# Cross-attention with layer norm, followed by a capacity-limited top-two expert layer

A Trainium2 kernel in Tile, and a series of changes to it. Each change is traced through the code, then its result is given.

The attention part walks through 128 units, each one batch, one group of four heads and one block of 128 queries. Iteration n scores and softens units[n+1], turns weight matrices of units[n] and units[n-1], and multiplies units[n-2] by the values. Heads 0 and 1 are turned by DMAs into `laid_p` and 32×32 VectorE transposes; heads 2 and 3 go through TensorE transposes into the PSUM tag `pt` and a ScalarE copy. The PSUM pools fill all eight banks, and Tile derives waits from data and from the slots of each tag, while `with tc.manual_schedule():` encloses the loop. The second part selects tokens per expert, gathers their rows, runs the two expert layers and scatters the results.

## The inputs

The reference program's inputs, by name, type and shape:

~~~text
x: float32 [8, 512, 512]
ctx_1024: float32 [8, 512, 512]
g_xattn: float32 [1]
g_ffn: float32 [1]
L0_xattn_Wq: float32 [512, 512]
L0_xattn_bq: float32 [512]
L0_xattn_Wk: float32 [512, 512]
L0_xattn_bk: float32 [512]
L0_xattn_Wv: float32 [512, 512]
L0_xattn_bv: float32 [512]
L0_xattn_Wo: float32 [512, 512]
L0_xattn_bo: float32 [512]
L0_ffn_Wr: float32 [512, 8]
L0_ffn_br: float32 [8]
L0_ffn_W1: float32 [8, 512, 2048]
L0_ffn_b1: float32 [8, 2048]
L0_ffn_W2: float32 [8, 2048, 512]
L0_ffn_b2: float32 [8, 512]
~~~

## The kernel

This version passes the check below. Parts that the changes do not touch are left out, as marked.

~~~python
from contextlib import ExitStack
import concourse.bass as bass
import concourse.tile as tile
from concourse import mybir
from concourse.masks import make_identity
from concourse._compat import with_exitstack
F32 = mybir.dt.float32
BF16 = mybir.dt.bfloat16
I32 = mybir.dt.int32
AF = mybir.ActivationFunctionType
ALU = mybir.AluOpType
AX = mybir.AxisListType
PSUM = bass.MemoryType.PSUM
DRAM = bass.MemoryType.DRAM
P = 128
B, S, D = 8, 512, 512
NH, HD = 16, 32
QH = P // HD
VH = 2
DC = D // P
TT = S // P
NT = B * TT
E, HID = 8, 2048
HC = HID // P
CAP = 615
CH = 308
C2 = 2 * CH
NST = 5
COLS = [min(P, C2 - s * P) for s in range(NST)]
BL = 32
LB = [c // DC for c in COLS]
ROWS = [P, P, P, P, 112]
SPARE = NST * P
EPS = 1e-5
SCALE = 1.0 / float(HD) ** 0.5
BITS = 30
LEVEL = 3
NC = (1 << LEVEL) - 1
NONE = 1024
@with_exitstack
def gated_block(ctx: ExitStack, tc: tile.TileContext, a: dict, out: bass.AP):
    nc = tc.nc
    const = ctx.enter_context(tc.tile_pool(name="const", bufs=1))
    keep = ctx.enter_context(tc.tile_pool(name="keep", bufs=1))
    dram = ctx.enter_context(tc.tile_pool(name="dram", bufs=1, space=DRAM))
    ident = const.tile([P, P], F32, name="ident")
    make_identity(nc, ident)
    nhalf = const.tile([P, 1], F32, name="nhalf")
    nc.gpsimd.memset(nhalf, -0.5)
    def rows_of(ap, n, name):
        t = const.tile([P, n], F32, name=name)
        nc.sync.dma_start(out=t, in_=ap.partition_broadcast(P))
        return t
    logits = keep.tile([P, NT, E], F32, name="logits")
    probs_e = keep.tile([P, NT, E], F32, name="probs_e")
    gate = keep.tile([P, NT, E], F32, name="gate")
    xn_rows = dram.tile([B * S + SPARE, D + E], F32, name="xn_rows")
# ... lines 58 to 61 left out
    br_c = const.tile([P, 1], F32, name="br_c")
    wr = const.tile([P, DC, HD], F32, name="wr")
    for t in (br_c, wr):
        nc.gpsimd.memset(t, 0.0)
    def iota(name, shape, pattern, base=0, per_row=0, dt=F32):
        t = const.tile(shape, dt, name=name)
        nc.gpsimd.iota(
            t, pattern, base=base, channel_multiplier=per_row, allow_small_or_imprecise_dtypes=True
        )
        return t
# ... lines 72 to 80 left out
    behind = const.tile([P, P], BF16, name="behind")
    nc.vector.tensor_tensor(behind, at_r, at_c, ALU.is_ge)
    nc.vector.tensor_scalar(behind, behind, -1.0, None, ALU.mult)
    all_p = const.tile([P, P], BF16, name="all_p")
    nc.gpsimd.memset(all_p, 1.0)
    ones = const.tile([P, NT], F32, name="ones")
    nc.gpsimd.memset(ones, 1.0)
    steps = iota("steps", [P, NC], [[1, NC]], base=1, dt=I32)
    none = const.tile([P, D + E], F32, name="none")
    nc.gpsimd.memset(none, 0.0)
    def late_loads():
        for j in range(TT):
            nc.sync.dma_start(out=br_c[j * HD : j * HD + E, :], in_=a["br"].rearrange("(e o) -> e o", o=1))
        nc.sync.dma_start(out=wr[:, :, :E], in_=a["Wr"].rearrange("(c p) e -> p c e", p=P))
        for s in range(NST):
            r = slice(B * S + s * P, B * S + (s + 1) * P)
            nc.sync.dma_start(out=xn_rows[r, :], in_=none)
            nc.sync.dma_start(out=out[r, :], in_=none[:, :D])
    chosen = {}
    def choose_max(pool, b):
        mx = pool.tile([P, TT], F32, tag="mx", name="mx")
        lg = logits[:, b * TT : (b + 1) * TT, :]
        nc.vector.tensor_reduce(mx, lg, AX.X, ALU.max)
        pr = probs_e[:, b * TT : (b + 1) * TT, :]
        nc.vector.tensor_tensor(pr, lg, mx.unsqueeze(2).to_broadcast([P, TT, E]), ALU.subtract)
    def choose_exp(b):
        pr = probs_e[:, b * TT : (b + 1) * TT, :]
        nc.scalar.activation(pr, pr, AF.Exp)
    def choose_probs(pool, b):
        pr = probs_e[:, b * TT : (b + 1) * TT, :]
        sm = pool.tile([P, TT], F32, tag="sm", name="sm")
        nc.vector.tensor_reduce(sm, pr, AX.X, ALU.add)
        nc.vector.reciprocal(sm, sm)
        nc.vector.tensor_tensor(pr, pr, sm.unsqueeze(2).to_broadcast([P, TT, E]), ALU.mult)
        weight = pool.tile([P, TT, E], F32, tag="weight", name="weight")
        nc.gpsimd.tensor_scalar(weight, pr, tg_f, None, ALU.mult)
        nc.sync.dma_start(
            out=xn_rows[b * S : (b + 1) * S, D:].rearrange("(j p) e -> p j e", p=P), in_=weight
        )
    def choose_largest(pool, b, k):
        shape = [P, TT, E]
        p = probs_e[:, b * TT : (b + 1) * TT, :]
        if k:
            rest = pool.tile(shape, F32, tag="rest", name="rest")
            nc.vector.scalar_tensor_tensor(rest, chosen[b, 0], -2.0, p, ALU.mult, ALU.add)
            p = rest
        m = pool.tile([P, TT], F32, tag="m", name="m")
        nc.vector.tensor_reduce(m, p, AX.X, ALU.max)
        oh = chosen[b, k] = pool.tile(shape, F32, tag=f"oh{k}", name=f"oh{k}")
        nc.vector.tensor_tensor(oh, p, m.unsqueeze(2).to_broadcast(shape), ALU.is_equal)
        nc.vector.scalar_tensor_tensor(
            oh, oh, -float(E), e_m8.unsqueeze(1).to_broadcast(shape), ALU.mult, ALU.add
        )
        nc.vector.tensor_reduce(m, oh, AX.X, ALU.min)
        nc.vector.tensor_tensor(
            oh, e_m16.unsqueeze(1).to_broadcast(shape), m.unsqueeze(2).to_broadcast(shape), ALU.is_equal
        )
    def choose_gates(b):
        oh0, oh1 = chosen.pop((b, 0)), chosen.pop((b, 1))
        g = gate[:, b * TT : (b + 1) * TT, :]
        nc.vector.tensor_tensor(oh0, oh0, oh1, ALU.add)
        nc.vector.tensor_tensor(g, probs_e[:, b * TT : (b + 1) * TT, :], oh0, ALU.mult)
        nc.vector.scalar_tensor_tensor(g, oh0, -1.0, g, ALU.add, ALU.add)
    with ExitStack() as at:
        wts = at.enter_context(tc.tile_pool(name="wts", bufs=1))
        acts = at.enter_context(tc.tile_pool(name="acts", bufs=2))
        probs = at.enter_context(tc.tile_pool(name="probs", bufs=2))
        small = at.enter_context(tc.tile_pool(name="small", bufs=4))
        ps_s = at.enter_context(tc.tile_pool(name="ps_s", bufs=2, space=PSUM))
        ps_t = at.enter_context(tc.tile_pool(name="ps_t", bufs=2, space=PSUM))
        ps_p = at.enter_context(tc.tile_pool(name="ps_p", bufs=1, space=PSUM))
        ps_o = at.enter_context(tc.tile_pool(name="ps_o", bufs=1, space=PSUM))
        x_in, ctx_t, xn_t, q_t, k_t, v_s, o_t = {}, {}, {}, {}, {}, {}, {}
        w = {}
        def load_w(n, first=0, end=D):
            if first == 0:
                w[n] = wts.tile([P, DC, D], F32, name=f"w{n}")
            o = slice(first, end)
            nc.sync.dma_start(
                out=w[n][:, :, o], in_=a[f"W{n}_t"][:, o].rearrange("(c p) o -> p c o", p=P)
            )
        def load_ctx(b, parts=1):
            ctx_t[b] = acts.tile([P, DC, S], F32, tag="ctx_t", name=f"ctx_t{b}")
            src = a["ctx_t"][b].rearrange("(c p) s -> p c s", p=P)
            n = DC // parts
            for i in range(parts):
                r = slice(i * n, (i + 1) * n)
                nc.sync.dma_start(out=ctx_t[b][:, r, :], in_=src[:, r, :])
        def load_x(b, j, use):
            t = acts.tile([P, D], F32, tag=f"x_{use}", name=f"x_{use}", bufs=2 + 2 * use)
            nc.sync.dma_start(out=t, in_=a["x"][b, j * P : (j + 1) * P, :])
            x_in[use, b, j] = t
        def load_bias(n):
            t = wts.tile([P, DC], F32, name=f"b{n}")
            nc.sync.dma_start(out=t, in_=a[f"b{n}_t"])
            return t
        stat = {}
        def norm_stats(key, src):
            mv = small.tile([P, 2], F32, name="mv")
            st = small.tile([P, 6], F32, name="bnst")
            nc.vector.bn_stats(st, src)
            nc.vector.bn_aggr(mv, st)
            rstd = small.tile([P, 1], F32, name="rstd")
            nc.vector.tensor_scalar(rstd, mv[:, 1:2], EPS, None, ALU.add)
            nc.gpsimd.tensor_tensor(rstd, rstd, nhalf, ALU.pow)
            stat[key] = (src, mv, rstd)
        def norm_apply(key):
            src, mv, rstd = stat.pop(key)
            xn = probs.tile([P, D], F32, tag="xn", name="xn", bufs=3)
            nc.vector.tensor_scalar(xn, src, mv[:, 0:1], rstd, ALU.subtract, ALU.mult)
            return xn
        def turned(src):
            pt = ps_t.tile([P, DC, P], F32, tag="pt", name="pt")
            for c in range(DC):
                nc.tensor.transpose(pt[:, c, :], src[:, c * P : (c + 1) * P], ident)
            return pt
        rows_n = {}
        def ln1_stats(b, j):
            norm_stats((1, b, j), x_in.pop((1, b, j)))
        def ln1_apply(b, j):
            rows_n[1, b, j] = norm_apply((1, b, j))
        def ln1_turn(b, j):
            if j == 0:
                xn_t[b] = acts.tile([P, DC, S], F32, tag="xn_t", name=f"xn_t{b}")
            pt = turned(rows_n.pop((1, b, j)))
            nc.scalar.copy(xn_t[b][:, :, j * P : (j + 1) * P], pt)
        def ln2_stats(b, j):
            norm_stats((2, b, j), x_in[2, b, j])
        def ln2_apply(b, j):
            t = b * TT + j
            xn = norm_apply((2, b, j))
            nc.sync.dma_start(out=out[t * P : (t + 1) * P, :], in_=x_in.pop((2, b, j)))
            nc.sync.dma_start(out=xn_rows[t * P : (t + 1) * P, :D], in_=xn)
            rows_n[2, b, j] = xn
        def ln2_turn(b, j):
            if j == 0:
                rows_n[3, b] = probs.tile([P, DC, TT, P], F32, tag="xn2_t", name="xn2_t", bufs=1)
            pt = turned(rows_n.pop((2, b, j)))
            nc.scalar.copy(rows_n[3, b][:, :, j, :], pt)
        def route(b):
            xt = rows_n.pop((3, b))
            pl = ps_t.tile([P, S], F32, tag="pt", name="pl")[:, :P]
            for c in range(DC):
                for j in range(TT):
                    nc.tensor.matmul(
                        pl[j * HD : (j + 1) * HD, :],
                        lhsT=wr[:, c, :],
                        rhs=xt[:, c, j, :],
                        start=(c == 0),
                        stop=(c == DC - 1),
                    )
            lt = small.tile([P, P], F32, name="lt", bufs=1)
            nc.scalar.activation(lt, pl, AF.Identity, bias=br_c)
            rows_n[4, b] = lt
        def route_turn(b):
            pl = ps_t.tile([P, S], F32, tag="pt", name="pl_t")[:, :P]
            nc.tensor.transpose(pl, rows_n.pop((4, b)), ident)
            nc.vector.tensor_copy(
                logits[:, b * TT : (b + 1) * TT, :], pl.rearrange("p (j e) -> p j e", j=TT)[:, :, :E]
            )
        def group(lhs, rhs, ps=None):
            if ps is None:
                ps = ps_p.tile([P, S], F32, tag="pj", name="pj")
            for ic in range(DC):
                nc.tensor.matmul(ps, lhsT=lhs(ic), rhs=rhs(ic), start=(ic == 0), stop=(ic == DC - 1))
            return ps
        def cols(i):
            return slice(i * P, (i + 1) * P)
        def proj_q(b, c, ps=None):
            ps = group(lambda ic: w["q"][:, ic, cols(c)], lambda ic: xn_t[b][:, ic, :], ps)
            q_t[b, c] = acts.tile([P, S], F32, tag="q_t", name="q_t")
            nc.scalar.activation(
                q_t[b, c].rearrange("p (t j q) -> p t q j", t=TT, q=DC),
                ps.rearrange("p (t q j) -> p t q j", t=TT, q=DC),
                AF.Identity,
                bias=bq[:, c : c + 1],
                scale=SCALE,
            )
        def proj_k(b, c, ps=None):
            ps = group(lambda ic: w["k"][:, ic, cols(c)], lambda ic: ctx_t[b][:, ic, :], ps)
            k_t[b, c] = acts.tile([P, S], F32, tag="k_t", name="k_t")
            nc.scalar.activation(
                k_t[b, c].rearrange("p (g c i) -> p c g i", g=DC, c=DC),
                ps.rearrange("p (c g i) -> p c g i", g=DC, c=DC),
                AF.Identity,
                bias=bk[:, c : c + 1],
            )
        def proj_v(b, j, ps=None):
            if j == 0:
                v_s[b] = acts.tile([P, TT, D], F32, tag="v_s", name=f"v_s{b}")
            ps = group(lambda ic: ctx_t[b][:, ic, cols(j)], lambda ic: w["v"][:, ic, :], ps)
            nc.vector.tensor_tensor(v_s[b][:, j, :], ps, bv_b, ALU.add)
        def add_bo(b, j):
            x = x_in[2, b, j]
            nc.gpsimd.tensor_tensor(x, x, bo_b, ALU.add)
        def proj_o(b, j, ps=None):
            x = x_in[2, b, j]
            ps = group(lambda ic: o_t[b][:, ic, cols(j)], lambda ic: w["o"][:, ic, :], ps)
            nc.vector.scalar_tensor_tensor(x, ps, tg_x, x, ALU.mult, ALU.add)
        p_sb, laid_p, p_t, sums, values = {}, {}, {}, {}, {}
        def scores(u):
            b, c, qc = u
            if qc == 0:
                sums[b, c] = small.tile([P, TT, QH], F32, name="sums", bufs=2)
            ps = [ps_s.tile([P, 2, S], F32, tag="s", name="s") for _ in range(2)]
            for i in range(QH):
                r = slice(i * HD, (i + 1) * HD)
                nc.tensor.matmul(
                    ps[i // 2][:, i % 2, :],
                    lhsT=q_t[b, c][r, cols(qc)],
                    rhs=k_t[b, c][r, :],
                    start=True,
                    stop=True,
                )
            nm = small.tile([P, QH], F32, name="nm")
            for i in range(2):
                nc.vector.tensor_reduce(nm[:, 2 * i : 2 * i + 2], ps[i], AX.X, ALU.max, negate=True)
            return ps, nm
        def soften(u, ps, nm):
            b, c, qc = u
            pr = probs.tile([P, DC, VH, P], F32, tag="pr", name="pr")
            for i in range(QH):
                to, of = pr[:, :, i, :] if i < VH else None, ps[i // 2][:, i % 2, :]
                if i < VH:
                    of = of.rearrange("p (g k) -> p g k", g=DC)
                else:
                    p_sb[u, i] = probs.tile([P, S], F32, tag=f"pr{i}", name=f"pr{i}")
                    to = p_sb[u, i].rearrange("p (c g k) -> p g c k", c=DC, g=DC)
                    of = of.rearrange("p (g c k) -> p g c k", c=DC, g=DC)
                nc.scalar.activation(
                    to, of, AF.Exp, bias=nm[:, i : i + 1], accum_out=sums[b, c][:, qc, i : i + 1]
                )
                if i == VH - 1:
                    laid_p[u] = probs.tile([P, DC, VH, P], F32, tag="laid_p", name="laid_p")
                    for g in (0, 2, 1, 3):
                        (nc.sync if g < 2 else nc.scalar).dma_start(
                            out=laid_p[u][g * BL : (g + 1) * BL].rearrange("p q h k -> p (q h k)"),
                            in_=pr[:, g].rearrange("p h k -> p (h k)"),
                        )
        def turn_heads(u):
            laid = laid_p.pop(u)
            for i in range(VH):
                p_t[u, i] = probs.tile([P, TT, P], F32, tag=f"p_t{i}", name=f"p_t{i}")
                nc.vector.transpose(
                    p_t[u, i].rearrange("p c (q j) -> p q c j", q=DC),
                    laid[:, :, i].rearrange("p q (c i) -> p q c i", c=DC),
                )
        def turn_head(u, i):
            pt = turned(p_sb.pop((u, i)))
            p_t[u, i] = probs.tile([P, TT, P], F32, tag=f"p_t{i}", name=f"p_t{i}")
            nc.scalar.copy(
                p_t[u, i].rearrange("p c (q j) -> p c q j", q=DC), pt.rearrange("p c (j q) -> p c q j", q=DC)
            )
        def weighted(u):
            b, c, qc = u
            if qc == 0:
                values[b, c] = ps_o.tile([P, S], F32, tag="po", name="po")
            for kc in range(TT):
                for i in range(QH):
                    h = QH * c + i
                    nc.tensor.matmul(
                        values[b, c][i * HD : (i + 1) * HD, cols(qc)],
                        lhsT=v_s[b][:, kc, h * HD : (h + 1) * HD],
                        rhs=p_t[u, i][:, kc, :],
                        start=(kc == 0),
                        stop=(kc == TT - 1),
                    )
        def over_sums(b, c):
            rc = small.tile([P, TT, QH], F32, name="rc", bufs=2)
            nc.vector.reciprocal(rc, sums.pop((b, c)))
            wide = small.tile([P, TT, QH, HD], F32, name="wide", bufs=1)
            nc.gpsimd.tensor_copy(wide, rc.unsqueeze(3).to_broadcast([P, TT, QH, HD]))
            return wide
        def divide(b, c, wide):
            if c == 0:
                o_t[b] = acts.tile([P, DC, S], F32, tag="o_t", name=f"o_t{b}")
            pt = ps_t.tile([P, TT, P], F32, tag="pt", name="pt_r")
            for qc in range(TT):
                nc.tensor.transpose(pt[:, qc, :], wide[:, qc, :, :].rearrange("p h d -> p (h d)"), ident)
            over = probs.tile([P, S], F32, tag="over", name="over", bufs=1)
            nc.scalar.copy(
                over.rearrange("p (t q j) -> p t q j", t=TT, q=DC),
                pt.rearrange("p t (j q) -> p t q j", q=DC),
            )
            nc.vector.tensor_tensor(o_t[b][:, c, :], values.pop((b, c)), over, ALU.mult)
        pre, main, more = {}, {}, {}
        def put(table, b, t, f, *args):
            n = b * DC * TT + t
            assert n < B * DC * TT
            table.setdefault(n, []).append((f, *args))
        def put_ln2(b, when, b_at, j, t):
# ... lines 372 to 376 left out
            if j == TT - 1:
# ... lines 378 to 381 left out
                put(pre, b_at, when[3], choose_probs, small, b)
                if len(when) > 4:
                    put(pre, b_at, when[4], choose_largest, small, b, 0)
                    put(pre, b_at, when[5], choose_largest, small, b, 1)
# ... lines 386 to 403 left out
        for j in range(TT):
            put(more, B - 1, 12 + j, add_bo, B - 1, j)
        def loads(b, c, qc):
            if (c, qc) == (2, 2) and b + 2 < B:
                load_ctx(b + 2, DC)
            if qc == 0:
                if b + 1 < B and c == 0:
                    for j in range(2, TT):
                        load_x(b + 1, j, 1)
                if b + 2 < B and c == 3:
                    for j in range(2):
                        load_x(b + 2, j, 1)
                if c == DC - 1:
                    for j in range({B - 1: TT, B - 2: 2}.get(b, 1)):
                        load_x(b, j, 2)
                elif b == B - 1 and c == 0:
                    load_x(b - 1, 2, 2)
                    load_x(b - 1, 3, 2)
                elif 0 < b < B - 1:
                    load_x(b - 1, c + 1, 2)
        with tc.manual_schedule():
            bk = load_bias("k")
            bq = load_bias("q")
            load_w("k", 0, P)
            load_ctx(0, DC)
            bv_b = wts.tile([P, D], F32, name="bv_b")
            nc.sync.dma_start(out=bv_b, in_=a["bv"].partition_broadcast(P))
            load_w("v")
            for j in range(TT):
# ... lines 433 to 440 left out
            bo_b = wts.tile([P, D], F32, name="bo_b")
            nc.sync.dma_start(out=bo_b, in_=a["bo"].partition_broadcast(P))
            late_loads()
            nc.gpsimd.tensor_scalar(bq, bq, SCALE, None, ALU.mult)
            def other():
                return ps_o.tile([P, S], F32, tag="po", name="pj_o")
# ... lines 447 to 460 left out
            proj_q(0, 0, other())
            units = [(b, c, qc) for b in range(B) for c in range(DC) for qc in range(TT)]
            soften(units[0], *scores(units[0]))
            proj_v(0, 2)
            proj_v(0, 3, other())
            nc.gpsimd.tensor_scalar(bo_b, bo_b, tg_x, None, ALU.mult)
            last = B - 1
            for n in range(len(units) + 2):
                if n < len(units):
                    loads(*units[n])
                done = units[n - 1] if 0 < n <= len(units) else None
                if done:
                    turn_heads(done)
                nxt = units[n + 1] if n + 1 < len(units) else None
                if nxt:
                    ps, nm = scores(nxt)
                if n < len(units):
                    turn_head(units[n], 2)
                for f, *args in pre.pop(n, ()):
                    f(*args)
                of = units[n - 2] if n > 1 else None
                if of and of[2]:
                    weighted(of)
                    if of[2] == TT - 1:
                        wide = over_sums(*of[:2])
                if nxt:
                    soften(nxt, ps, nm)
                if n == len(units):
                    choose_largest(small, last - 1, 0)
                    choose_largest(small, last - 1, 1)
                    choose_gates(last - 1)
                for f, *args in main.pop(n, ()):
                    f(*args)
                if n < len(units):
                    turn_head(units[n], 3)
                if of and not of[2]:
                    weighted(of)
                if of and of[2] == TT - 1:
                    divide(*of[:2], wide)
                for f, *args in more.pop(n, ()):
                    f(*args)
            assert not pre and not main and not more
            banks = [ps_s.tile([P, 2, S], F32, tag="s", name="s_o")[:, 0, :] for _ in range(2)]
            banks.append(ps_p.tile([P, S], F32, tag="pj", name="pj"))
            banks.append(ps_o.tile([P, S], F32, tag="po", name="po"))
            def project(j):
                proj_o(last, j, banks[j])
                ln2_stats(last, j)
                ln2_apply(last, j)
# ... lines 510 to 524 left out
            nc.scalar.activation(small.tile([P, 1], F32, name="idle"), tg_f, AF.Silu)
    rt = ctx.enter_context(tc.tile_pool(name="rt", bufs=1))
    hot = ctx.enter_context(tc.tile_pool(name="hot", bufs=2))
    wp = ctx.enter_context(tc.tile_pool(name="wp", bufs=1))
    ps_h = ctx.enter_context(tc.tile_pool(name="ps_h", bufs=6, space=PSUM))
    ps_x = ctx.enter_context(tc.tile_pool(name="ps_x", bufs=2, space=PSUM))
    tt, stt, ts = nc.vector.tensor_tensor, nc.vector.scalar_tensor_tensor, nc.vector.tensor_scalar
    tt_g = nc.gpsimd.tensor_tensor
    def rtile(name, shape, dt=F32):
        return rt.tile(shape, dt, name=name)
    b1 = rtile("b1", [P, E * HC])
    nc.sync.dma_start(out=b1, in_=a["b1_t"])
    b2 = rtile("b2", [P, E * DC])
    nc.sync.dma_start(out=b2, in_=a["b2_t"])
    NP = HC // 2
    def sums_of(a11, a12, a21, a22, s1, s2, s4):
        tt_g(s1, a21, a22, ALU.add)
        tt_g(s2, s1, a11, ALU.subtract)
        tt_g(a21, a11, a21, ALU.subtract)
        tt_g(s4, a12, s2, ALU.subtract)
    w1, s1w = {}, {}
    def load_w1(e, i):
        t = wp.tile([P, DC, 2, P], F32, tag="w1", name="w1", bufs=4)
        for g in range(2):
            c0 = (i + g * NP) * P
            nc.sync.dma_start(
                out=t[:, :, g, :], in_=a["W1"][e, :, c0 : c0 + P].rearrange("(c p) h -> p c h", p=P)
            )
        w1[e, i] = t
    def sum_w1(e, i):
        t = w1[e, i]
        s = wp.tile([P, 3, 2, P], F32, tag="s1w", name="s1w", bufs=2)
        sums_of(t[:, 0:2, 0, :], t[:, 2:4, 0, :], t[:, 0:2, 1, :], t[:, 2:4, 1, :], s[:, 0], s[:, 1], s[:, 2])
        s1w[e, i] = s
    w2, s2w = {}, {}
    def load_w2(e, m, k, g, bufs):
        t = wp.tile([P, NP, P], F32, tag=f"w2_{k}{g}", name=f"w2_{k}{g}", bufs=bufs)
        r, c0 = slice(k * NP * P, (k + 1) * NP * P), (m + g * DC // 2) * P
        nc.sync.dma_start(out=t, in_=a["W2"][e, r, c0 : c0 + P].rearrange("(c p) d -> p c d", p=P))
        w2[e, m, k, g] = t
    def sum_w2(e, m):
        a = [w2[e, m, k, g] for g in range(2) for k in range(2)]
        s2w[e, m] = [wp.tile([P, NP, P], F32, tag=f"s2w{i}", name=f"s2w{i}") for i in range(3)]
        for i in range(0, NP, 2):
            sums_of(*(t[:, i : i + 2] for t in (*a, *s2w[e, m])))
    slots = rtile("slots", [P, E, NST], I32)
    found = {}
    def candidates(e):
        thr = hot.tile([P, 1], I32, tag="thr", name="thr", bufs=4)
        nc.vector.memset(thr, 0)
        cand = hot.tile([P, NC], I32, tag="cand", name="cand")
        ts(cand, steps, BITS - LEVEL, None, ALU.logical_shift_left)
        found[e] = (BITS - LEVEL, thr, cand, None)
        count(e)
    def count(e):
        shift, thr, cand, _ = found[e]
        mask = hot.tile([P, NC, NT], BF16, tag="mask", name="mask")
# ... lines 582 to 587 left out
        cnt = hot.tile([P, NC], BF16, tag="cnt", name="cnt")
        with nc.allow_low_precision(reason="whole numbers up to 32"):
            nc.vector.tensor_reduce(cnt, mask, AX.X, ALU.add)
        found[e] = (shift, thr, cand, cnt)
    def narrow(e):
        shift, thr, _, cnt = found[e]
        ps = ps_x.tile([P, NC], F32, tag="x", name="cnt_ps")
        nc.tensor.matmul(ps, lhsT=all_p, rhs=cnt, start=True, stop=True)
        if shift:
            ahead = hot.tile([P, NC], I32, tag="ahead", name="ahead")
            ts(ahead, steps, shift - LEVEL, None, ALU.logical_shift_left)
            tt(ahead, ahead, thr.to_broadcast([P, NC]), ALU.bitwise_or)
        reach = hot.tile([P, NC], F32, tag="reach", name="reach")
        part = hot.tile([P, 1], F32, tag="part", name="part")
        ts(reach, ps, float(CAP), None, ALU.is_ge, ALU.add, accum_out=part)
        bits = hot.tile([P, 1], I32, tag="bits", name="bits")
        ts(bits, part, float(1 << shift), None, ALU.mult)
        if shift:
            cand = hot.tile([P, NC], I32, tag="cand", name="cand")
            tt(cand, ahead, bits.to_broadcast([P, NC]), ALU.bitwise_or)
        nxt = hot.tile([P, 1], I32, tag="thr", name="thr", bufs=4)
# ... lines 609 to 614 left out
    def above(e):
        thr = found[e].bitcast(F32)
        kept[e] = hot.tile([P, 2, NT], BF16, tag="kept", name="kept")
        ts(kept[e][:, 0], gate[:, :, e], thr, None, ALU.is_gt)
        ts(kept[e][:, 1], gate[:, :, e], thr, None, ALU.is_equal)
    def places(e):
        k = kept.pop(e)
        flat = k.rearrange("p i u -> p (i u)")
        ps = ps_x.tile([P, 2, 2, NT], F32, tag="x", name="rank_ps")
        nc.tensor.matmul(ps[:, 0].rearrange("p i u -> p (i u)"), lhsT=all_p, rhs=flat, start=True, stop=True)
        nc.tensor.matmul(ps[:, 1].rearrange("p i u -> p (i u)"), lhsT=behind, rhs=flat, start=True, stop=True)
        run = hot.tile([P, 2, NT], F32, tag="run", name="run")
        for i in range(2):
            nc.vector.tensor_tensor_scan(run[:, i], ones, ps[:, 0, i], 0.0, ALU.mult, ALU.add)
        n = hot.tile([P, 2], F32, tag="n", name="n")
# ... lines 630 to 632 left out
        place = hot.tile([P, 2, NT], F32, tag="place", name="place")
# ... lines 634 to 636 left out
        pos = hot.tile([P, NT], I32, tag="pos", name="pos")
        stt(pos, place[:, 0], float(NONE), place[:, 1], ALU.add, ALU.add)
        hl = hi_lo[e] = hot.tile([P, 2, NT], I32, tag="hi_lo", name="hi_lo")
# ... lines 640 to 643 left out
    def one_hot(e, g):
        u0 = g * step
        if g == 0:
            bt = by_tile[e] = hot.tile([P, 3, NT, NST], BF16, tag="by_tile", name="by_tile")
# ... lines 648 to 656 left out
        by_lane[e, g] = hot.tile([P, step, P], BF16, tag="by_lane", name="by_lane")
# ... lines 658 to 663 left out
    def slot_tokens(e, g):
        u0 = g * step
        if g == 0:
            slot_ps[e] = ps_h.tile([P, 3, NST], F32, tag="ps", name="slot_ps")
        bt, bl, ps = by_tile[e], by_lane.pop((e, g)), slot_ps[e]
        for j in range(step):
            nc.tensor.matmul(
                ps,
                lhsT=bl[:, j, :],
                rhs=bt[:, :, u0 + j, :],
                start=(g == 0 and j == 0),
                stop=(g == 3 and j == step - 1),
            )
        if g == 3:
            at = hot.tile([P, 3, NST], F32, tag="at", name="at")
            nc.vector.tensor_copy(at, ps)
            tok = hot.tile([P, NST], F32, tag="tok", name="tok")
            stt(tok, at[:, 1, :], float(P), at[:, 2, :], ALU.mult, ALU.add)
            tt(tok, tok, spare, ALU.add)
            tt(at[:, 0, :], at[:, 0, :], spare, ALU.mult)
            tt(slots[:, e, :], tok, at[:, 0, :], ALU.subtract)
    ex = None
    xg, xg_t, tg, gates, o_t, h = {}, {}, {}, {}, {}, {}
    lhalf, rhalf = slice(0, CH), slice(CH, C2)
    def gather(e):
        xg[e] = []
        for s in range(NST):
            t = ex.tile([P, D + E], F32, tag="xg", name="xg", bufs=NST)
            nc.gpsimd.indirect_dma_start(
                out=t,
                out_offset=None,
                in_=xn_rows[:, :],
                in_offset=bass.IndirectOffsetOnAxis(ap=slots[:, e, s : s + 1], axis=0),
            )
            xg[e].append(t)
    laid, rows_out = {}, {}
    def lay_in(e, s):
        t = laid[e, s] = ex.tile([P, D], F32, tag="laid", name="laid", bufs=3)
        for g in range(DC):
            nc.sync.dma_start(out=t[g * BL : (g + 1) * BL, :], in_=xg[e][s][:, g * P : (g + 1) * P])
    def turn_laid(e, s):
        if s == 0:
            xg_t[e] = ex.tile([P, DC, C2 + DC * 2], F32, tag="xg_t", name="xg_t")
            gates[e] = ex.tile([P, NST], F32, tag="gates", name="gates", bufs=2)
        t = laid.pop((e, s)).rearrange("p (q i c) -> p c q i", q=DC, c=DC)
        if LB[s] == BL:
            to = xg_t[e][:, :, s * P : (s + 1) * P].rearrange("p c (q j) -> p c q j", q=DC)
            nc.vector.transpose(to, t)
        else:
            for q in range(DC):
                j0 = s * P + q * LB[s]
                nc.vector.transpose(xg_t[e][:, :, j0 : j0 + BL], t[:, :, q, :])
        nc.gpsimd.tensor_copy(gates[e][:, s : s + 1], xg[e][s][:, D + e : D + e + 1])
    def lay_out(e, s):
        t = ex.tile([P, D], F32, tag="laid", name="laid", bufs=3)
        to = t.rearrange("p (q c i) -> p q c i", q=DC, c=DC)
        if LB[s] == BL:
            nc.vector.transpose(to, o_t[e][:, :, s * P : (s + 1) * P].rearrange("p c (q j) -> p q c j", q=DC))
        else:
            for q in range(DC):
                j0 = s * P + q * LB[s]
                nc.vector.transpose(to[:, q], o_t[e][:, :, j0 : j0 + BL])
        m = ROWS[s]
        rows_out[e, s] = ex.tile([P, D], F32, tag="eo", name="eo", bufs=3)
        for g in range(DC):
            nc.sync.dma_start(
                out=rows_out[e, s][:m, g * P : (g + 1) * P], in_=t[g * BL : g * BL + m // DC, :]
            )
    last_gates = rtile("last_gates", [P, NST])
    last_slots = rtile("last_slots", [P, NST], I32)
    def in_order(e):
        for to, of in ((last_gates, gates[e]), (last_slots, slots[:, e, :])):
            for s, n in ((slice(0, NST - 1), BL), (slice(NST - 1, NST), LB[-1])):
                for q in range(DC):
                    nc.sync.dma_start(out=to[q * n : (q + 1) * n, s], in_=of[q : n * DC : DC, s])
            r = slice(COLS[-1], ROWS[-1])
            nc.sync.dma_start(out=to[r, NST - 1 :], in_=of[r, NST - 1 :])
    def put_laid(e, s):
        m = ROWS[s]
        eo = rows_out.pop((e, s))
        nc.scalar.activation(eo[:m, :], eo[:m, :], AF.Copy, scale=gates[e][:m, s : s + 1])
        put(e, s, eo, slots[:, e, :])
    def turn(e, s):
        if s == 0:
            xg_t[e] = ex.tile([P, DC, C2 + DC * 2], F32, tag="xg_t", name="xg_t")
            gates[e] = ex.tile([P, NST], F32, tag="gates", name="gates", bufs=2)
        t, m = xg[e][s], COLS[s]
        pt = ps_x.tile([P, DC, P], F32, tag="x", name="pt_x")
        rows = t[:m, :D].rearrange("p (i c) -> p c i", c=DC)
        for c in range(DC):
            nc.tensor.transpose(pt[:, c, :m], rows[:, c], ident[:m, :m])
        to = xg_t[e][:, :, s * P : s * P + m].rearrange("p c (q j) -> p c q j", q=DC)
        (nc.scalar.copy if e == 0 and s == 3 else nc.vector.tensor_copy)(
            to, pt[:, :, :m].rearrange("p c (j q) -> p c q j", q=DC)
        )
        m = ROWS[s]
        nc.gpsimd.tensor_copy(gates[e][:m, s : s + 1], t[:m, D + e : D + e + 1])
    def sums_t(b11, b12, b21, b22, t1, t2, t4):
        tt(t1, b12, b11, ALU.subtract)
        tt(t2, b22, t1, ALU.subtract)
        tt(b12, b22, b12, ALU.subtract)
        tt(t4, b21, t2, ALU.subtract)
    def sum_x(e):
        x = xg_t[e]
        t = tg[e] = ex.tile([P, 3, 2, CH], F32, tag="tg", name="tg")
        sums_t(x[:, 0:2, lhalf], x[:, 0:2, rhalf], x[:, 2:4, lhalf], x[:, 2:4, rhalf], t[:, 0], t[:, 1], t[:, 2])
    def product(lhs, rhs, ps=None, middle=None):
        onto = ps is not None
        if not onto:
            ps = ps_h.tile([P, CH], F32, tag="ps", name="ps")
        n = len(lhs)
        for k in range(n):
            if middle and k == n // 2:
                middle()
            nc.tensor.matmul(
                ps,
                lhsT=lhs[k],
                rhs=rhs[k],
                start=(k == 0 and not onto),
                stop=(k == n - 1),
                skip_group_check=onto,
            )
        return ps
    def temp(name, bufs=2):
        return ex.tile([P, CH], F32, tag=name, name=name, bufs=bufs)
    def up(e, i, hook):
        w, s, x = w1.pop((e, i)), s1w.pop((e, i)), xg_t[e]
        k0, k1 = range(2), range(2, 4)
        if i == 0:
            h[e] = {}
        hh = h[e]
        def silu(q, g, src):
            hh[q, i] = ex.tile([P, CH], F32, tag=f"h{q}_{i}", name=f"h{q}_{i}")
            j = e * HC + i + g * NP
            nc.scalar.activation(hh[q, i], src, AF.Silu, bias=b1[:, j : j + 1])
# ... lines 799 to 804 left out
        def go_on():
            silu("11", 0, c11)
            hook(1)
# ... lines 808 to 810 left out
        def third():
            return product([s[:, 2, k, :] for k in k0], [x[:, k, rhalf] for k in k1])
        def fifth():
            return product([s[:, 0, k, :] for k in k0], [t[:, 0, k, :] for k in k0])
# ... lines 815 to 839 left out
    def sum_h(e, i):
        hh = h[e]
        for q in ("t1", "t2", "t4"):
            hh[q, i] = ex.tile([P, CH], F32, tag=f"h{q}_{i}", name=f"h{q}_{i}")
        sums_t(*(hh[q, i] for q in ("11", "12", "21", "22", "t1", "t2", "t4")))
    def down(e, m, hook):
        hh = h[e]
        if m == 0:
            o = o_t[e] = ex.tile([P, DC, NST * P], F32, tag="o_t", name="o_t")
# ... lines 849 to 856 left out
        def middle():
            hook(len(done) - 0.5)
        def prod(lhs, q, ps=None, part=middle):
            ps = product([lhs[:, i, :] for i in range(NP)], [hh[q, i] for i in range(NP)], ps, part)
            done.append(q)
            return ps
        def load(k, g, bufs):
            if more:
                load_w2(*nxt, k, g, bufs)
# ... lines 866 to 889 left out
        def third(part=middle):
            p3 = prod(s4, "22", None, part)
            stt(o[:, m, rhalf], p3, bias[0], v, ALU.add, ALU.add)
# ... lines 893 to 904 left out
    def put_rows(e, s):
        m = ROWS[s]
        pt = ps_x.tile([P, D], F32, tag="x", name="pt_o")
        for c in range(DC):
            nc.tensor.transpose(pt[:m, c * P : (c + 1) * P], o_t[e][:, c, s * P : s * P + m], ident)
        eo = ex.tile([P, D], F32, tag="eo", name="eo", bufs=3)
# ... lines 911 to 916 left out
        put(e, s, eo, last_slots)
    def put(e, s, eo, to):
        m = ROWS[s]
        put = nc.gpsimd.indirect_dma_start(
# ... lines 921 to 930 left out
    with tc.manual_schedule():
# ... lines 932 to 936 left out
        ex = ctx.enter_context(tc.tile_pool(name="ex", bufs=1))
# ... lines 938 to 948 left out
        idle = ps_h.tile([P, P], F32, tag="ps", name="idle")
        def busy(n):
            for _ in range(n):
                nc.tensor.matmul(idle, lhsT=ident, rhs=ident, start=True, stop=True)
# ... lines 953 to 957 left out
        def routing(e):
            yield lambda: candidates(e)
            for _ in range(BITS // LEVEL - 1):
                yield lambda: narrow(e)
            yield lambda: (narrow(e), above(e))
            yield lambda: places(e)
            for g in range(4):
                yield lambda g=g: (one_hot(e, g), g and slot_tokens(e, g - 1))
            yield lambda: (slot_tokens(e, 3), gather(e))
        left = [step for e in range(1, E) for step in routing(e)]
        def route_on():
            if left:
                left.pop(0)()
# ... lines 971 to 1029 left out
def kernel(**inputs):
# ... lines 1031 to 1034 left out
    def chunks(v, axis, *parts):
        a, b = v.shape[:axis], v.shape[axis + 1 :]
        return v.reshape(*a, *parts, *b).swapaxes(axis, axis + 1).reshape(v.shape)
# ... lines 1038 to 1056 left out
    aps = {
        k.removeprefix("in_"): nc.dram_tensor(k, v.shape, mybir.dt.from_np(v.dtype), kind="ExternalInput").ap()
        for k, v in arrays.items()
    }
    out = nc.dram_tensor("out_x", (B * S + SPARE, D), F32, kind="ExternalOutput").ap()
# ... lines 1062 to 1066 left out
~~~

## The check

Each version is built for the chip and then run in the instruction-level simulator with its race detector on. The run must end, and the outputs must be finite and agree with the reference within bounds. A version can fail by a data race (a PSUM bank conflict among them), a semaphore race, a deadlock, NaN or inf, wrong values, a read of memory that it has not written, or a refusal by the build. The simulator fills memory that was never written with NaN and refuses most reads of bytes that still belong to an earlier tile. Tile gives a tile its slot at its first write; tiles of one tag take their slots in the order in which the code first writes them, while other ready work may be reordered; a deadlock over slots is found when the kernel is built.

## Change 1, to the kernel above

~~~diff
--- before.py
+++ after.py
@@ -147,9 +147,9 @@
         probs = at.enter_context(tc.tile_pool(name="probs", bufs=2))
         small = at.enter_context(tc.tile_pool(name="small", bufs=4))
         ps_s = at.enter_context(tc.tile_pool(name="ps_s", bufs=2, space=PSUM))
-        ps_t = at.enter_context(tc.tile_pool(name="ps_t", bufs=2, space=PSUM))
+        ps_t = at.enter_context(tc.tile_pool(name="ps_t", bufs=1, space=PSUM))
         ps_p = at.enter_context(tc.tile_pool(name="ps_p", bufs=1, space=PSUM))
-        ps_o = at.enter_context(tc.tile_pool(name="ps_o", bufs=1, space=PSUM))
+        ps_o = at.enter_context(tc.tile_pool(name="ps_o", bufs=2, space=PSUM))
         x_in, ctx_t, xn_t, q_t, k_t, v_s, o_t = {}, {}, {}, {}, {}, {}, {}
         w = {}
         def load_w(n, first=0, end=D):
@@ -474,17 +474,17 @@
                 nxt = units[n + 1] if n + 1 < len(units) else None
                 if nxt:
                     ps, nm = scores(nxt)
-                if n < len(units):
-                    turn_head(units[n], 2)
                 for f, *args in pre.pop(n, ()):
                     f(*args)
                 of = units[n - 2] if n > 1 else None
-                if of and of[2]:
+                if of:
                     weighted(of)
                     if of[2] == TT - 1:
                         wide = over_sums(*of[:2])
                 if nxt:
                     soften(nxt, ps, nm)
+                if n < len(units):
+                    turn_head(units[n], 2)
                 if n == len(units):
                     choose_largest(small, last - 1, 0)
                     choose_largest(small, last - 1, 1)
@@ -493,8 +493,6 @@
                     f(*args)
                 if n < len(units):
                     turn_head(units[n], 3)
-                if of and not of[2]:
-                    weighted(of)
                 if of and of[2] == TT - 1:
                     divide(*of[:2], wide)
                 for f, *args in more.pop(n, ()):
~~~

The change takes one buffer from `ps_t` and gives it to `ps_o`, moves `turn_head(units[n], 2)` behind `soften(nxt, ps, nm)`, and calls `weighted(of)` at one place for every `qc`. Two things are to be checked: whether each `pt` tile can be evacuated before the next one needs the only slot of `ps_t`, and whether `pr2` has a slot for `soften(nxt, ps, nm)` while `units[n]` is unturned.

Tag `pt` is written by `turned`, `route`, `route_turn` and `divide`, and each use is read in the call that writes it: `turn_head`, `ln1_turn`, `ln2_turn` and `divide` by `nc.scalar.copy`, `route` by `nc.scalar.activation`, `route_turn` by `nc.vector.tensor_copy`. The copy in `turn_head` also needs a slot of `p_t2` or `p_t3`. Each of these tags has two, held in iteration n by units[n-2] and units[n-1]. `if of:` now calls `weighted(of)` for every `qc` ahead of both `turn_head` calls, so units[n-2] is read by matmuls that TensorE meets first. The copy depends on nothing behind it, and the single `pt` slot is emptied before the next call writes it.

In iteration n `soften(nxt, ps, nm)` writes `pr2` of units[n+1]. Iteration n-1 turned units[n-1], so units[n] holds one of the two slots and the other is free. `turn_head(units[n], 2)` then releases its slot for iteration n+1.

The banks add up to 4 for `ps_s`, 1 for `ps_t`, 1 for `ps_p` and 2 for `ps_o`, which is eight.

Verdict: it passes the check.

Result: the version passed the check.

## Change 2, to the kernel above

~~~diff
--- before.py
+++ after.py
@@ -16,7 +16,6 @@
 B, S, D = 8, 512, 512
 NH, HD = 16, 32
 QH = P // HD
-VH = 2
 DC = D // P
 TT = S // P
 NT = B * TT
@@ -298,50 +297,41 @@
             return ps, nm
         def soften(u, ps, nm):
             b, c, qc = u
-            pr = probs.tile([P, DC, VH, P], F32, tag="pr", name="pr")
+            pr = probs.tile([P, DC, QH, P], F32, tag="pr", name="pr")
             for i in range(QH):
-                to, of = pr[:, :, i, :] if i < VH else None, ps[i // 2][:, i % 2, :]
-                if i < VH:
-                    of = of.rearrange("p (g k) -> p g k", g=DC)
-                else:
-                    p_sb[u, i] = probs.tile([P, S], F32, tag=f"pr{i}", name=f"pr{i}")
-                    to = p_sb[u, i].rearrange("p (c g k) -> p g c k", c=DC, g=DC)
-                    of = of.rearrange("p (g c k) -> p g c k", c=DC, g=DC)
                 nc.scalar.activation(
-                    to, of, AF.Exp, bias=nm[:, i : i + 1], accum_out=sums[b, c][:, qc, i : i + 1]
+                    pr[:, :, i, :],
+                    ps[i // 2][:, i % 2, :].rearrange("p (g k) -> p g k", g=DC),
+                    AF.Exp,
+                    bias=nm[:, i : i + 1],
+                    accum_out=sums[b, c][:, qc, i : i + 1],
                 )
-                if i == VH - 1:
-                    laid_p[u] = probs.tile([P, DC, VH, P], F32, tag="laid_p", name="laid_p")
-                    for g in (0, 2, 1, 3):
-                        (nc.sync if g < 2 else nc.scalar).dma_start(
-                            out=laid_p[u][g * BL : (g + 1) * BL].rearrange("p q h k -> p (q h k)"),
-                            in_=pr[:, g].rearrange("p h k -> p (h k)"),
-                        )
-        def turn_heads(u):
-            laid = laid_p.pop(u)
-            for i in range(VH):
-                p_t[u, i] = probs.tile([P, TT, P], F32, tag=f"p_t{i}", name=f"p_t{i}")
+            laid_p[u] = probs.tile([P, DC, QH, P], F32, tag="laid_p", name="laid_p")
+            for g in (0, 2, 1, 3):
+                (nc.sync if g < 2 else nc.scalar).dma_start(
+                    out=laid_p[u][g * BL : (g + 1) * BL].rearrange("p q h k -> p (q h k)"),
+                    in_=pr[:, g].rearrange("p h k -> p (h k)"),
+                )
+        def turn_heads(u, heads):
+            if heads[0] == 0:
+                p_t[u] = probs.tile([P, QH, TT, P], F32, tag="p_t", name="p_t")
+            for i in heads:
                 nc.vector.transpose(
-                    p_t[u, i].rearrange("p c (q j) -> p q c j", q=DC),
-                    laid[:, :, i].rearrange("p q (c i) -> p q c i", c=DC),
+                    p_t[u][:, i].rearrange("p c (q j) -> p q c j", q=DC),
+                    laid_p[u][:, :, i].rearrange("p q (c i) -> p q c i", c=DC),
                 )
-        def turn_head(u, i):
-            pt = turned(p_sb.pop((u, i)))
-            p_t[u, i] = probs.tile([P, TT, P], F32, tag=f"p_t{i}", name=f"p_t{i}")
-            nc.scalar.copy(
-                p_t[u, i].rearrange("p c (q j) -> p c q j", q=DC), pt.rearrange("p c (j q) -> p c q j", q=DC)
-            )
         def weighted(u):
             b, c, qc = u
             if qc == 0:
                 values[b, c] = ps_o.tile([P, S], F32, tag="po", name="po")
+            pt = p_t.pop(u)
             for kc in range(TT):
                 for i in range(QH):
                     h = QH * c + i
                     nc.tensor.matmul(
                         values[b, c][i * HD : (i + 1) * HD, cols(qc)],
                         lhsT=v_s[b][:, kc, h * HD : (h + 1) * HD],
-                        rhs=p_t[u, i][:, kc, :],
+                        rhs=pt[:, i, kc, :],
                         start=(kc == 0),
                         stop=(kc == TT - 1),
                     )
@@ -470,31 +460,28 @@
                     loads(*units[n])
                 done = units[n - 1] if 0 < n <= len(units) else None
                 if done:
-                    turn_heads(done)
+                    turn_heads(done, (0, 1))
                 nxt = units[n + 1] if n + 1 < len(units) else None
                 if nxt:
                     ps, nm = scores(nxt)
-                if n < len(units):
-                    turn_head(units[n], 2)
                 for f, *args in pre.pop(n, ()):
                     f(*args)
                 of = units[n - 2] if n > 1 else None
-                if of and of[2]:
+                if of:
                     weighted(of)
                     if of[2] == TT - 1:
                         wide = over_sums(*of[:2])
                 if nxt:
                     soften(nxt, ps, nm)
+                if done:
+                    turn_heads(done, (2, 3))
+                    laid_p.pop(done)
                 if n == len(units):
                     choose_largest(small, last - 1, 0)
                     choose_largest(small, last - 1, 1)
                     choose_gates(last - 1)
                 for f, *args in main.pop(n, ()):
                     f(*args)
-                if n < len(units):
-                    turn_head(units[n], 3)
-                if of and not of[2]:
-                    weighted(of)
                 if of and of[2] == TT - 1:
                     divide(*of[:2], wide)
                 for f, *args in more.pop(n, ()):
~~~

The change sends all four heads through `laid_p` and vector transposes into one `p_t` tile per unit, and drops `turn_head`. Two things are to be checked: whether the two slots of `laid_p` suffice when `soften(nxt, ps, nm)` precedes `turn_heads(done, (2, 3))`, and whether heads 2 and 3 reach `weighted` with queries and keys in the order that `v_s` and `divide` expect.

At `soften(nxt, ps, nm)` units[n-1] and units[n] hold both slots of `laid_p`. The four DMAs for units[n+1], issued by SP and ScalarE, wait for `turn_heads(done, (2, 3))`, which is VectorE work. Ahead of it VectorE has heads 0 and 1, the reductions of `scores`, the work of `pre` and the reciprocal of `over_sums`, all issued before this `soften`. The last transposes need only `laid_p` of units[n-1], sent in iteration n-2, and the `p_t` slot that heads 0 and 1 took. None of this VectorE work waits for the four DMAs, so the slot is released and they start.

`proj_q` puts token 32q+j of a block at column 4j+q, so `pr` has that query on partition 4j+q. The DMA moves it to partition 32g+j, block q, and the transpose to column 32q+j, with key 32g+i of chunk c on partition 32g+i. This mapping holds for every head. It gives natural token order, the order of keys in `v_s` and of queries in `over`. Heads 2 and 3 of units[n-2] were written in iteration n-1, before `weighted` pops them.

Verdict: it passes the check.

Result: the version passed the check.

## Change 3, on top of change 1

~~~diff
--- before.py
+++ after.py
@@ -318,11 +318,11 @@
                             in_=pr[:, g].rearrange("p h k -> p (h k)"),
                         )
         def turn_heads(u):
+            p_t[u] = probs.tile([P, QH, TT, P], F32, tag="p_t", name="p_t")
             laid = laid_p.pop(u)
             for i in range(VH):
-                p_t[u, i] = probs.tile([P, TT, P], F32, tag=f"p_t{i}", name=f"p_t{i}")
                 nc.vector.transpose(
-                    p_t[u, i].rearrange("p c (q j) -> p q c j", q=DC),
+                    p_t[u][:, i].rearrange("p c (q j) -> p q c j", q=DC),
                     laid[:, :, i].rearrange("p q (c i) -> p q c i", c=DC),
                 )
         def turn_head(u, i):
@@ -335,13 +335,14 @@
             b, c, qc = u
             if qc == 0:
                 values[b, c] = ps_o.tile([P, S], F32, tag="po", name="po")
+            pt = p_t.pop(u)
             for kc in range(TT):
                 for i in range(QH):
                     h = QH * c + i
                     nc.tensor.matmul(
                         values[b, c][i * HD : (i + 1) * HD, cols(qc)],
                         lhsT=v_s[b][:, kc, h * HD : (h + 1) * HD],
-                        rhs=p_t[u, i][:, kc, :],
+                        rhs=pt[:, i, kc, :],
                         start=(kc == 0),
                         stop=(kc == TT - 1),
                     )
@@ -483,16 +484,16 @@
                         wide = over_sums(*of[:2])
                 if nxt:
                     soften(nxt, ps, nm)
-                if n < len(units):
-                    turn_head(units[n], 2)
+                if done:
+                    turn_head(done, 2)
                 if n == len(units):
                     choose_largest(small, last - 1, 0)
                     choose_largest(small, last - 1, 1)
                     choose_gates(last - 1)
                 for f, *args in main.pop(n, ()):
                     f(*args)
-                if n < len(units):
-                    turn_head(units[n], 3)
+                if done:
+                    turn_head(done, 3)
                 if of and of[2] == TT - 1:
                     divide(*of[:2], wide)
                 for f, *args in more.pop(n, ()):
~~~

The change makes `p_t[u]` one tile that `turn_heads` allocates and `weighted` pops, and runs both `turn_head` calls on `done` instead of `units[n]`. Two things are to be checked: whether the two slots each of `pr2` and `pr3` are freed in time for `soften(nxt, ps, nm)`, and whether every head of `p_t[u]` that `weighted` reads has been written.

`done` is None at n = 0, so nothing is turned there, and units[0] and units[1] hold both slots of `pr2` and both of `pr3`. At n = 1 `soften(nxt, ps, nm)` needs a third of each. For `pr2`, TensorE runs the transposes of `turn_head(done, 2)`; they fill the one `pt` slot and release units[0]. For `pr3`, the activation with i = 3 waits for the transposes of `turn_head(done, 3)`. Those wait for `pt`, which the `nc.scalar.copy` of `turn_head(done, 2)` has to empty. That copy stands behind the activation on ScalarE, whose queue is strict FIFO by the Trainium skill, "PSUM — Partial Sum Buffer". Activation, transposes and copy wait on one another, with two of two `pr3` slots and one of one `pt` slot taken.

`turn_heads` writes heads 0 and 1 of `p_t[u]`, while `turn_head` still fills separate tiles `p_t[u, i]`. `weighted` reads `pt[:, i, kc, :]` for i = 2 and 3, which no line writes: in a run, a read of memory that it has not written. The slot circle is met first, because it stops the build.

Verdict: it deadlocks.

Result: the version deadlocked.

~~~text
DeadlockException: Deadlock detected!
Tile pt_392 (needed by I-393, InstMatmult from kernel.py::195) is waiting for a slot of tag 'pt' (without tag= or offset=, a tile's tag is its name) of pool 'ps_t' (bufs=1); all of that tag's slots are held by pt_378.
Tile pr3_376 (needed by I-377, InstActivation from kernel.py::310) is waiting for a slot of tag 'pr3' (without tag= or offset=, a tile's tag is its name) of pool 'probs' (bufs=2); all of that tag's slots are held by pr3_300, pr3_338.
If the tiles on a line above must be live at the same time, raise bufs= for their tag or give some of them another tag.
  line 1061, in kernel: with tile.TileContext(nc) as tc:
~~~

## Change 4, on top of change 1

~~~diff
--- before.py
+++ after.py
@@ -483,8 +483,8 @@
                         wide = over_sums(*of[:2])
                 if nxt:
                     soften(nxt, ps, nm)
-                if n < len(units):
-                    turn_head(units[n], 2)
+                if done:
+                    turn_head(done, 2)
                 if n == len(units):
                     choose_largest(small, last - 1, 0)
                     choose_largest(small, last - 1, 1)
~~~

The change runs `turn_head` for head 2 on `done` instead of `units[n]`, one iteration later, and leaves head 3 where it was. Two things are to be checked: whether `p_t[u, 2]` is written before `weighted` reads it, the last unit included, and whether the `pr2` slot that `soften(nxt, ps, nm)` needs can be freed by transposes that come later in the code.

`turn_head(done, 2)` writes `p_t[u, 2]` of units[n-1] in iteration n, and `weighted(of)` takes that unit in iteration n+1. There are 128 units: `done` is units[127] at n = 128, and `weighted` reads it at n = 129, the last of 130 trips. Head 2 is always written one trip ahead of its reader.

At `soften(nxt, ps, nm)` units[n-1] and units[n] hold both slots of `pr2`, so the activation with i = 2 waits for the four transposes of `turn_head(done, 2)`. They belong to TensorE, which has its own instruction stream (the Trainium skill, "Trainium Architecture — The Big Picture"). They need the `pt` slot, and every earlier `pt` tile has its reader ahead of this `soften`. The `weighted(of)` before them reads copies made in iterations n-1 and n-2. So the transposes run and units[n-1] releases `pr2`.

ScalarE goes on to i = 3. Iteration n-1 turned head 3 of units[n-1], so one `pr3` slot is free. The copy of head 2 follows and empties `pt` for `turn_head(units[n], 3)`. No wait leads back to itself.

Verdict: it passes the check.

Result: the version passed the check.

## Change 5, on top of change 2

~~~diff
--- before.py
+++ after.py
@@ -146,9 +146,9 @@
         probs = at.enter_context(tc.tile_pool(name="probs", bufs=2))
         small = at.enter_context(tc.tile_pool(name="small", bufs=4))
         ps_s = at.enter_context(tc.tile_pool(name="ps_s", bufs=2, space=PSUM))
-        ps_t = at.enter_context(tc.tile_pool(name="ps_t", bufs=2, space=PSUM))
+        ps_t = at.enter_context(tc.tile_pool(name="ps_t", bufs=1, space=PSUM))
         ps_p = at.enter_context(tc.tile_pool(name="ps_p", bufs=1, space=PSUM))
-        ps_o = at.enter_context(tc.tile_pool(name="ps_o", bufs=1, space=PSUM))
+        ps_o = at.enter_context(tc.tile_pool(name="ps_o", bufs=2, space=PSUM))
         x_in, ctx_t, xn_t, q_t, k_t, v_s, o_t = {}, {}, {}, {}, {}, {}, {}
         w = {}
         def load_w(n, first=0, end=D):
~~~

The change takes one buffer from `ps_t` and gives it to `ps_o`, leaving the order of the calls as it was. Two things are to be checked: whether every user of tag `pt` has its tile read out before the next one needs the single slot, and whether the PSUM pools together still fit in eight banks.

Tag `pt` is used by `ln1_turn`, `ln2_turn`, `route`, `route_turn` and `divide`. Each writes its tile on TensorE and issues the reader in the same call: `nc.scalar.copy` in three of them, `nc.scalar.activation` in `route`, `nc.vector.tensor_copy` in `route_turn`. A reader on ScalarE can stand behind the two DMAs of `soften(nxt, ps, nm)` that wait there for a `laid_p` slot. `turn_heads(done, (2, 3))` on VectorE releases that slot. It reads `laid_p` of units[n-1] and writes a `p_t` slot already taken, and the VectorE work ahead of it comes from calls whose `pt` readers precede this `soften`. The DMAs therefore start, the readers behind them run, and the next writer finds the slot empty.

A tile of tag `s` is [P, 2, S] in F32, 4 KiB or two banks, and two slots make four banks. `pt`, `pj` and `po` tiles take 2 KiB, one bank each: 1 + 1 + 2. The sum is eight of eight banks. `values[b, c]` keeps one `po` slot until `divide`, and the next `values` opens one iteration later, so two slots cover it.

Verdict: it passes the check.

Result: the version passed the check.

## Change 6, on top of change 1

~~~diff
--- before.py
+++ after.py
@@ -233,7 +233,7 @@
             nc.scalar.activation(lt, pl, AF.Identity, bias=br_c)
             rows_n[4, b] = lt
         def route_turn(b):
-            pl = ps_t.tile([P, S], F32, tag="pt", name="pl_t")[:, :P]
+            pl = ps_o.tile([P, S], F32, tag="po", name="pl_t")[:, :P]
             nc.tensor.transpose(pl, rows_n.pop((4, b)), ident)
             nc.vector.tensor_copy(
                 logits[:, b * TT : (b + 1) * TT, :], pl.rearrange("p (j e) -> p j e", j=TT)[:, :, :E]
~~~

The change moves the PSUM tile `pl_t` of `route_turn` from `ps_t`, tag `pt`, to `ps_o`, tag `po`. Two things are to be checked: whether `ps_o` has a free slot for `pl_t` whenever `route_turn` runs beside an open `values[b, c]`, and whether the `po` tile in `banks` and the last `pl_t` can both get slots at the tail.

`values[b, c]` takes a `po` slot in `weighted` at `qc == 0`. `divide` reads it three iterations later, when `of[2] == TT - 1`, and the next `values` opens one iteration after that. One of the two slots is thus the most that `values` holds. `route_turn` writes `pl_t` by one transpose and reads it by `nc.vector.tensor_copy` into `logits` in the same call, and that copy needs no further slot. A `pl_t` beside an open `values[b, c]` makes two tiles for two slots. A `po` tile is [P, S] in F32, 2 KiB, a whole bank, so the transpose touches neither the sums nor the written-bits of `values`.

The last `divide` runs at n = 129, ahead of `banks`. Its `po` tile is first written by `proj_o(last, j, banks[j])` for j = 3 and read there by `nc.vector.scalar_tensor_tensor`. The last `pl_t` needs `rows_n[4, b]`, which `route` makes from all four `ln2_turn` blocks, and block 3 comes from `ln2_apply(last, j)` after that `proj_o`. Each takes one of two slots, and both get theirs.

Verdict: it passes the check.

Result: the version passed the check.

## Change 7, on top of change 4

~~~diff
--- before.py
+++ after.py
@@ -318,30 +318,30 @@
                             in_=pr[:, g].rearrange("p h k -> p (h k)"),
                         )
         def turn_heads(u):
+            p_t[u] = probs.tile([P, QH, TT, P], F32, tag="p_t", name="p_t")
             laid = laid_p.pop(u)
             for i in range(VH):
-                p_t[u, i] = probs.tile([P, TT, P], F32, tag=f"p_t{i}", name=f"p_t{i}")
                 nc.vector.transpose(
-                    p_t[u, i].rearrange("p c (q j) -> p q c j", q=DC),
+                    p_t[u][:, i].rearrange("p c (q j) -> p q c j", q=DC),
                     laid[:, :, i].rearrange("p q (c i) -> p q c i", c=DC),
                 )
         def turn_head(u, i):
             pt = turned(p_sb.pop((u, i)))
-            p_t[u, i] = probs.tile([P, TT, P], F32, tag=f"p_t{i}", name=f"p_t{i}")
             nc.scalar.copy(
-                p_t[u, i].rearrange("p c (q j) -> p c q j", q=DC), pt.rearrange("p c (j q) -> p c q j", q=DC)
+                p_t[u][:, i].rearrange("p c (q j) -> p c q j", q=DC), pt.rearrange("p c (j q) -> p c q j", q=DC)
             )
         def weighted(u):
             b, c, qc = u
             if qc == 0:
                 values[b, c] = ps_o.tile([P, S], F32, tag="po", name="po")
+            pt = p_t.pop(u)
             for kc in range(TT):
                 for i in range(QH):
                     h = QH * c + i
                     nc.tensor.matmul(
                         values[b, c][i * HD : (i + 1) * HD, cols(qc)],
                         lhsT=v_s[b][:, kc, h * HD : (h + 1) * HD],
-                        rhs=p_t[u, i][:, kc, :],
+                        rhs=pt[:, i, kc, :],
                         start=(kc == 0),
                         stop=(kc == TT - 1),
                     )
@@ -491,8 +491,8 @@
                     choose_gates(last - 1)
                 for f, *args in main.pop(n, ()):
                     f(*args)
-                if n < len(units):
-                    turn_head(units[n], 3)
+                if done:
+                    turn_head(done, 3)
                 if of and of[2] == TT - 1:
                     divide(*of[:2], wide)
                 for f, *args in more.pop(n, ()):
~~~

The change gathers the four heads of a unit into one `p_t[u]` tile, which `turn_head` now also fills, and runs head 3 on `done` as well. Two things are to be checked: whether all four heads of `p_t[u]` are written before `weighted` pops it, and whether the transposes that free `pr3` for `soften(nxt, ps, nm)` can get the single `pt` slot without waiting on that `soften`.

`turn_heads(done)` allocates `p_t[u]` for units[n-1] and writes heads 0 and 1; both `turn_head` calls of the same iteration write heads 2 and 3 into `p_t[u][:, i]`. `weighted` pops that unit in iteration n+1. Tag `p_t` has two slots, for units[n-2] and units[n-1]. In code order all four heads precede their reader, and this place holds.

At n = 0 `done` is None, so when n = 1 begins units[0] and units[1] hold both slots of `pr3`. `soften(nxt, ps, nm)` for units[2] needs a third. Its i = 2 activation gets a `pr2` slot, because TensorE runs the transposes of `turn_head(done, 2)` into the one `pt` slot. Its i = 3 activation waits for units[0] to release `pr3`, which only the transposes of `turn_head(done, 3)` do. Those wait for `pt`, held until the `nc.scalar.copy` of head 2. ScalarE takes its instructions in order, and that copy is behind the i = 3 activation. Activation waits for transposes, transposes for copy, copy for activation: two of two `pr3` slots and one of one `pt` slot are taken, and none of the three can move.

Verdict: it deadlocks.

Result: the version deadlocked.

~~~text
DeadlockException: Deadlock detected!
Tile pt_391 (needed by I-392, InstMatmult from kernel.py::195) is waiting for a slot of tag 'pt' (without tag= or offset=, a tile's tag is its name) of pool 'ps_t' (bufs=1); all of that tag's slots are held by pt_378.
Tile pr3_376 (needed by I-377, InstActivation from kernel.py::310) is waiting for a slot of tag 'pr3' (without tag= or offset=, a tile's tag is its name) of pool 'probs' (bufs=2); all of that tag's slots are held by pr3_300, pr3_338.
If the tiles on a line above must be live at the same time, raise bufs= for their tag or give some of them another tag.
  line 1060, in kernel: with tile.TileContext(nc) as tc:
~~~

## Change 8, on top of change 5

~~~diff
--- before.py
+++ after.py
@@ -248,13 +248,7 @@
         def proj_q(b, c, ps=None):
             ps = group(lambda ic: w["q"][:, ic, cols(c)], lambda ic: xn_t[b][:, ic, :], ps)
             q_t[b, c] = acts.tile([P, S], F32, tag="q_t", name="q_t")
-            nc.scalar.activation(
-                q_t[b, c].rearrange("p (t j q) -> p t q j", t=TT, q=DC),
-                ps.rearrange("p (t q j) -> p t q j", t=TT, q=DC),
-                AF.Identity,
-                bias=bq[:, c : c + 1],
-                scale=SCALE,
-            )
+            nc.scalar.activation(q_t[b, c], ps, AF.Identity, bias=bq[:, c : c + 1], scale=SCALE)
         def proj_k(b, c, ps=None):
             ps = group(lambda ic: w["k"][:, ic, cols(c)], lambda ic: ctx_t[b][:, ic, :], ps)
             k_t[b, c] = acts.tile([P, S], F32, tag="k_t", name="k_t")
~~~

The change makes `proj_q` write `q_t[b, c]` in the column order of `ps`, without the rearrangement of queries inside each block of 128. Two things are to be checked: whether `over` in `divide` has its columns in the same query order as `values[b, c]`, and whether the columns of `o_t[b]` are in the token order of the `x_in` rows to which `proj_o` adds.

With `nc.scalar.activation(q_t[b, c], ps, AF.Identity, bias=bq[:, c : c + 1], scale=SCALE)` column r of a block is token r, so partition r = 4j+q of `pr` and of `sums` is token 4j+q. The DMAs of `soften` put partition 4j+q at row 32g+j, block q, and `turn_heads` writes it to column 32q+j of `p_t`. Column 32q+j of `values[b, c]` therefore belongs to token 4j+q. `divide` transposes `wide` and copies column 4j+q of `pt` to column 32q+j of `over`. Both factors belong to the same token, and the division is right.

`o_t[b]` keeps that order: column 32q+j of a block holds token 4j+q. `proj_o` takes `o_t[b][:, ic, cols(j)]` as `lhsT`, so its output partition 32q+j is added to row 32q+j of `x_in[2, b, j]`. `load_x` reads those rows, and the rows behind `xn_t`, with the same slice of `a["x"]`. Row 1 receives the attention of row 4, row 32 that of row 1. 32q+j equals 4j+q only for rows 0 and 127 of each 128, so 126 rows get another token's finite result, and the output is wrong.

Verdict: it gives wrong values.

Result: the version gave wrong values.

~~~text
output 0 (8, 512, 512): relative error 2.070e-01 (under 2e-2 is asked for); farthest at (6, 83, 322): -0.12995991110801697 for -1.6160283088684082
~~~

## Change 9, on top of change 5

~~~diff
--- before.py
+++ after.py
@@ -218,7 +218,7 @@
             nc.scalar.copy(rows_n[3, b][:, :, j, :], pt)
         def route(b):
             xt = rows_n.pop((3, b))
-            pl = ps_t.tile([P, S], F32, tag="pt", name="pl")[:, :P]
+            pl = ps_o.tile([P, S], F32, tag="po", name="pl")[:, :P]
             for c in range(DC):
                 for j in range(TT):
                     nc.tensor.matmul(
@@ -232,7 +232,7 @@
             nc.scalar.activation(lt, pl, AF.Identity, bias=br_c)
             rows_n[4, b] = lt
         def route_turn(b):
-            pl = ps_t.tile([P, S], F32, tag="pt", name="pl_t")[:, :P]
+            pl = ps_o.tile([P, S], F32, tag="po", name="pl_t")[:, :P]
             nc.tensor.transpose(pl, rows_n.pop((4, b)), ident)
             nc.vector.tensor_copy(
                 logits[:, b * TT : (b + 1) * TT, :], pl.rearrange("p (j e) -> p j e", j=TT)[:, :, :E]
~~~

The change moves the PSUM tiles of `route` and `route_turn` from `ps_t`, tag `pt`, to `ps_o`, tag `po`. Two things are to be checked: whether `pl` and `pl_t` can each get a slot of `ps_o` while `values[b, c]` holds one until `divide`, and whether the matmuls of `route` leave the partial sums in `values[b, c]` and their written-bits untouched.

`po` has two slots. `values[b, c]` holds one from `weighted` at `qc == 0` to `divide`, and the next `values` opens one iteration later. `route` writes `pl` by 16 matmuls and reads it into `lt` by `nc.scalar.activation` in the same call. `route_turn` transposes `lt`, so `pl` has been read by then, and `nc.vector.tensor_copy` empties `pl_t`. At most one of the pair stands beside `values`. A reader behind the ScalarE DMAs of `soften` is not stuck: those wait for `turn_heads(done, (2, 3))`, VectorE work that uses no `po` slot, and every `pl` and `pl_t` written ahead of this `soften` has its reader ahead of it too, as has each `values` tile but the open one. Every request for a slot is met.

Each `po` tile is [P, S] in F32, 2048 bytes, one bank. The Trainium skill, "PSUM — Partial Sum Buffer", says a first matmul clears written-bits only in the bank of its output, over the quadrants it writes. `pl` and `values[b, c]` lie in different banks, so the sums and their bits stay. Inside `pl` the four interleaved groups start at partitions 0, 32, 64 and 96, one quadrant each, and do not clear each other.

Verdict: it passes the check.

Result: the version passed the check.
